# A change to a kernel

A Trainium2 kernel in raw Bass. Each change is traced through the code before it is run; then its result is given, and at the end why.

## The inputs

From the reference program:

~~~python
kernel_name = 'mk_seq_preln_d2_jaxref_r8_6e454f'
~~~

The reference program's inputs, by name, type and shape:

~~~text
L0_attn_x: float32 [8, 512, 128]
L0_attn_Wq: float32 [128, 128]
L0_attn_bq: float32 [128]
L0_attn_Wk: float32 [128, 128]
L0_attn_bk: float32 [128]
L0_attn_Wv: float32 [128, 128]
L0_attn_bv: float32 [128]
L0_attn_Wo: float32 [128, 128]
L0_attn_bo: float32 [128]
L0_attn_W1: float32 [128, 512]
L0_attn_b1: float32 [512]
L0_attn_W2: float32 [512, 128]
L0_attn_b2: float32 [128]
L0_attn_g1: float32 [128]
L0_attn_beta1: float32 [128]
L0_attn_g2: float32 [128]
L0_attn_beta2: float32 [128]
L0_ffn_Wr: float32 [128, 16]
L0_ffn_br: float32 [16]
L0_ffn_W1: float32 [16, 128, 512]
L0_ffn_b1: float32 [16, 512]
L0_ffn_W2: float32 [16, 512, 128]
L0_ffn_b2: float32 [16, 128]
L1_attn_w_qkv: float32 [384, 128]
L1_attn_b_qkv: float32 [384]
L1_attn_w1_write: float32 [64, 128]
L1_attn_w2_write: float32 [64, 128]
L1_attn_w1_read: float32 [64, 128]
L1_attn_w2_read: float32 [64, 128]
L1_attn_w_out: float32 [128, 128]
L1_attn_b_out: float32 [128]
L1_attn_decay_logits: float32 [16]
L1_attn_bias_scale: float32 [16]
L1_ffn_router_w: float32 [8, 128]
L1_ffn_w1: float32 [8, 512, 128]
L1_ffn_b1: float32 [8, 512]
L1_ffn_w2: float32 [8, 128, 512]
L1_ffn_b2: float32 [8, 128]
~~~

## The kernel

This version passes the check below. Parts that the changes do not touch are left out, as marked.

~~~python
from contextlib import ExitStack
import numpy as np
import concourse.bass as bass
from concourse import mybir
F32 = mybir.dt.float32
BF16 = mybir.dt.bfloat16
I32 = mybir.dt.int32
ALU = mybir.AluOpType
ACT = mybir.ActivationFunctionType
AX_X = mybir.AxisListType.X
P = 128
D = 128
B, S = 8, 512
T = S // P
H = 16
HD = D // H
QUAD = 4
F = 512
# ... lines 19 to 26 left out
CH = 2
CAP = TOK
ROW = D + 1
KR0 = STACK + 2
def sem(signal):
    return signal[0]
def per_turn(signal):
    return signal[1]
def turn(signal, i, n):
    return signal[0], i * signal[1] + (n + signal[2])
# ... lines 37 to 51 left out
def build(nc, ins, out):
    ctx = ExitStack()
    with ctx:
        def sb(name, shape, dt=F32):
            return ctx.enter_context(nc.sbuf_tensor(name, shape, dt))
        def dram(name, shape, dt):
            return nc.dram_tensor(name, shape, dt).ap()
        X = sb("X", [P, B * T, D])
# ... lines 60 to 63 left out
        XN = sb("XN", [P, T, D])
        YN = sb("YN", [P, T, D])
        YT = sb("YT", [P, S])
        stat = sb("stat", [P, T, 6])
        mv = sb("mv", [P, T, 2])
        ve = sb("ve", [P, T])
        rstd = sb("rstd", [P, T])
        common = dict(X=X, ident=ident, half=half, eps=eps, pad=pad, XN=XN, YN=YN, YT=YT, stat=stat, mv=mv, ve=ve, rstd=rstd)
# ... lines 72 to 86 left out
def load_inputs(nc, ins, c):
    loaded, made = c["loaded"], c["made"]
    with nc.Block() as block:
        @block.sync
        def _(sp):
            sp.dma_start(c["X"][:, :, :], ins["x"].rearrange("(n p) d -> p n d", p=P)).then_inc(loaded, 16)
# ... lines 93 to 103 left out
def norm_signals(sig, per):
    return {"stats": sig("norm_stats", T * per), "mean": sig("norm_mean", T * per),
            "eps_added": sig("norm_eps_added", per), "rstd": sig("norm_rstd", per), "out": sig("norm_out", T * per)}
def norm_measure(dve, c, norm, i, j, src):
    if j > 0:
        dve.wait_ge(*turn(norm["out"], i, j * T))
    for t in range(T):
        dve.bn_stats(c["stat"][:, t, :], src(t)).then_inc(sem(norm["stats"]), 1)
    dve.wait_ge(*turn(norm["stats"], i, (j + 1) * T))
    dve.memset(c["pad"][:, :], 0.0)
    for t in range(T):
# ... lines 115 to 120 stand in the diff
def norm_scale(dve, c, norm, i, j, dst, src):
    dve.wait_ge(*turn(norm["rstd"], i, j + 1))
# ... lines 123 to 128 stand in the diff
    sp.dma_start(parts_d[:, :, at:at + q1 - q0].rearrange("a p s -> p a s"), src[0:parts_d.shape[1], :, q0:q1]
                 ).then_inc(sem(signal), 16)
def stack_left(sp, stack, parts_d, signal, first):
    _, n, columns = stack.shape
    src = parts_d.rearrange("a (d h) s -> (a d) (h s)", h=H)[:, first * columns:(first + n) * columns]
    sp.dma_start(stack, src.unsqueeze(1).to_broadcast([src.shape[0], PARTS, n * columns])).then_inc(sem(signal), 16)
def stack_right(sp, stack, parts_d, signal, first):
    rows, n, columns = stack.shape
    src = parts_d.rearrange("b (d h) s -> d b (h s)", h=H)[:, :, first * columns:(first + n) * columns]
    for a in range(PARTS):
        at = a * rows // PARTS
        sp.dma_start(stack[at:at + rows // PARTS], src).then_inc(sem(signal), 16)
class Route:
    def __init__(self, nc, ctx, c, tag, E):
        def sb(name, shape, dt=F32):
            return ctx.enter_context(nc.sbuf_tensor(f"{tag}_{name}", shape, dt))
        self.nc, self.tag, self.E, self.first = nc, tag, E, tag == "L0"
        self.x, self.ident, self.eps, self.half = c["X"], c["ident"], c["eps"], c["half"]
# ... lines 147 to 151 left out
        self.mv = sb("rmv", [P, T, 2])
        self.ve = sb("rve", [P, T])
        self.rstd = sb("rrstd", [P, T])
        self.pad = sb("rpad", [P, 1])
        self.XN = sb("XN", [P, T, CH, ROW])
# ... lines 157 to 188 left out
    def signals(self, sig):
# ... lines 190 to 192 left out
        self.turned, self.copied, self.logits = sig("r_turned"), sig("r_copied"), sig("r_logits")
        self.steps, self.exped, self.ranked = sig("r_steps", self.STEPS), sig("r_exped"), sig("r_ranked")
        self.go = sig("r_go")
    def constants(self, pool, made):
        exact = dict(allow_small_or_imprecise_dtypes=True)
# ... lines 198 to 216 left out
    def tile_of(self, i, t):
        return self.x[:, bass.ds(i * T + t, 1), :].rearrange("p a d -> p (a d)")
    def take_stats(self, dve, i):
# ... lines 220 to 223 left out
        for t in range(T):
            dve.bn_aggr(self.mv[:, t, :], self.stat[:, t, :]).then_inc(sem(self.mean), 1)
    def root(self, pool, i):
        pool.wait_ge(*turn(self.mean, i, T))
        pool.tensor_tensor(self.ve[:, :], self.mv[:, :, 1], self.eps[:, :], ALU.add).then_inc(sem(self.eps_added), 1)
        pool.wait_ge(*turn(self.eps_added, i, 1))
        pool.tensor_tensor(self.rstd[:, :], self.ve[:, :], self.half[:, :], ALU.pow).then_inc(sem(self.rooted), 1)
    def scale(self, dve, i, ts, opening=False):
        if ts[0] == 0:
            dve.wait_ge(*turn(self.rooted, i, 1))
            dve.wait_ge(*turn(self.turned, i, 0))
            if not opening:
                dve.wait_ge(*turn((self.put, 16 * CH * T, 0), i, 0))
            dve.tensor_copy(self.XN[:, :, :, D:ROW].rearrange("p t k o -> p t (k o)").bitcast(I32),
                            self.dest[:, bass.ds(i * T, T), :]).then_inc(sem(self.scaled), 1)
        for t in ts:
            dve.tensor_scalar(self.XN[:, t, :, 0:D], over(self.tile_of(i, t), 1, CH), self.mv[:, t, 0:1],
                              self.rstd[:, t:t + 1], ALU.subtract, ALU.mult).then_inc(sem(self.scaled), 1)
    def turn_tokens(self, pe, i, bank):
        for t in range(T):
            last = pe.transpose(bank[:, t * P:(t + 1) * P], self.XN[:, t, 0, 0:D], self.ident[:, :])
        last.then_inc(sem(self.turned), 1)
    def copy_tokens(self, act, i, bank):
        act.wait_ge(*turn(self.turned, i, 1))
# ... lines 248 to 270 left out
    def choose(self, dve, i, part, bank):
# ... lines 272 to 277 left out
        at = bass.ds(i * T, T)
        top = [self.gate[:, k, at] if self.first else red[:, k, :] for k in range(CH)]
        def best(src, k, half):
            if half == 0:
                step(dve.tensor_reduce(top[k], src, AX_X, ALU.max))
                step(dve.tensor_tensor(eq, src, widen(top[k], E), ALU.is_equal))
# ... lines 284 to 334 left out
    def put_rows(self, pool, i):
# ... lines 336 to 338 left out
        for k in range(CH):
            for t in range(T):
                pool.indirect_dma_start(self.x_d, bass.IndirectOffsetOnAxis(self.place_i[:, k, t:t + 1], 0),
                                        self.XN[:, t, k, :], None).then_inc(self.put, 16)
def layer0_attention(nc, ins, c, r, expert_w1, expert_w2):
    with ExitStack() as ctx:
        def sb(name, shape, dt=F32):
            return ctx.enter_context(nc.sbuf_tensor(f"a_{name}", shape, dt))
        signals, flags = [], []
        def sig(name, per=1, start=1):
            signals.append((ctx.enter_context(nc.semaphore(f"a_{name}")), per, start))
            return signals[-1]
# ... lines 351 to 359 left out
        X, XN, YN, YT, ident = c["X"], c["XN"], c["YN"], c["YT"], c["ident"]
# ... lines 361 to 383 left out
        identb = sb("identb", [P, P], BF16)
        PT = w2_rows.rearrange("p (j k s) -> p j k s", k=2, s=S)
        pvs = sb("pvs", [P, S])
        rec = sb("rec", [P, T, QUAD])
        AT = sb("AT", [P, T, D])
        ATT = sb("ATT", [P, S])
        XB = sb("XB", [P, B * T, D])
        XA = sb("XA", [P, T, D])
        XC = sb("XC", [P, T, D])
        ZN = sb("ZN", [P, T, D])
        ZT = sb("ZT", [P, S])
# ... lines 395 to 400 stand in the diff
        PC = ctx.enter_context(nc.psum_tensor("a_PC", [P, S], F32))
        ST = ctx.enter_context(nc.psum_tensor("a_ST", [P, 2, S], F32))
        PV = ctx.enter_context(nc.psum_tensor("a_PV", [P, S], F32))
# ... lines 404 to 409 stand in the diff
        filled, maxed = sig("filled", LOGITS), sig("maxed", LOGITS, 3)
        at_turned, attT = sig("at_turned"), sig("attT")
        wo, resid = sig("wo"), sig("resid")
        z_turned, zT = sig("z_turned"), sig("zT")
        hidden, relu = sig("hidden", FC), sig("relu", FC)
        ffn, summed_up = sig("ffn"), sig("summed_up")
        summed, high, rest, mid, low = (sig(name, 2) for name in ("summed", "high", "rest", "mid", "low"))
        q_stored, k_stored = sig("q_stored", 16), sig("k_stored", 16)
        stacked = [sig(f"stacked{g}", 16 * (1 + PARTS)) for g in range(NQ)]
        mhigh, mlow, mturned, mset = sig("mhigh", NQ), sig("mlow", NQ), sig("mturned", NQ), sig("mset", NQ)
        mstacked = sig("mstacked", 32 * NQ, 33)
# ... lines 421 to 424 left out
        biased, biased2, added = sig("biased"), sig("biased2"), sig("added")
        r.signals(sig)
        r_made, blanked, cleared = flag("r_made"), flag("blanked"), flag("cleared")
        EARLY = {26: [("turned", 0)], 27: [("projected", 0)], 28: [("projected", 1)], 31: [("projected", 2)]}
# ... lines 429 to 435 left out
        def pieces(u, tail, n1, n2, routed):
            return ([(kind, -2, n) for kind, n in ROUTE.get(u, []) if routed]
                    + [(kind, -1, n) for kind, n in TAIL.get(u, []) if tail]
                    + [(kind, 1, n) for kind, n in LATE.get(u, []) if n1]
                    + [(kind, 2, n) for kind, n in EARLY.get(u, []) if n2])
        readers = {"turned": (yT, lambda n: 1), "projected": (lifted, lambda n: n + 1), "v": (vdone, lambda n: 1),
# ... lines 442 to 445 left out
        def order_of(tail, n1, n2, routed, before):
            uses = [use for u in range(UNITS) for use in pieces(u, tail, n1, n2, routed)]
            return dict(zip(uses, [before] + uses))
        FIRST = [("turned", 1, 0)] + [("projected", 1, n) for n in range(4)] + [("v", 1, 0)]
        SECOND = [use for u in range(UNITS) for use in pieces(u, False, False, True, False)]
        opening = dict(zip(FIRST + SECOND, [None] + FIRST + SECOND))
# ... lines 452 to 462 left out
        closing = dict(zip(LAST, [("ffn", -2, 1)] + LAST))
# ... lines 464 to 477 left out
        def _(sp):
# ... lines 479 to 523 left out
            def run(i, tail, n1, n2, routed, prev):
# ... lines 525 to 550 left out
        def _(pool):
# ... lines 552 to 570 left out
                pool.tensor_tensor(part[:, z, 2, :], rot[:, z, 1, :], part[:, z, 1, :], ALU.subtract
                                   ).then_inc(sem(low), 1)
            def bias_tokens(i):
                norm_wait(pool, norm, i, 0)
                pool.tensor_tensor(XB[:, bass.ds(i * T, T), :], XN[:, :, :], over(bo[:, :], 1, T), ALU.add
                                   ).then_inc(sem(biased), 1)
            def bias_more(i):
                pool.wait_ge(*turn(resid, i, 1))
                pool.wait_ge(*turn(added, i, 0))
                pool.tensor_tensor(XC[:, :, :], XA[:, :, :], over(b2[:, :], 1, T), ALU.add).then_inc(sem(biased2), 1)
            def add_up(i):
                pool.wait_ge(*turn(summed_up, i, 1))
# ... lines 583 to 597 stand in the diff
                    rest_of(i + 1, 0)
                    spin(i + 1, 1)
                    low_of(i + 1, 0)
                    rest_of(i + 1, 1)
# ... lines 602 to 612 stand in the diff
                    add_up(i - 1)
                if n2:
                    spin(i + 2, 0)
                if tail:
# ... lines 617 to 622 stand in the diff
            r.root(pool, B - 1)
            r.put_rows(pool, B - 1)
            pool.wait_ge(*turn(added, B, 0))
        @block.scalar
        def _(act):
            act.wait_ge(weights, block_weights)
            def evacuate(use, i):
                kind, batch, n = use
                b = i + batch
                if kind == "turned":
                    act.wait_ge(*turn(turned, b, 1))
                    act.wait_ge(*turn(valued, b, 0))
                    act.activation(YT[:, :], PC[:, :], ACT.Identity, scale=cols[:, 4:5], bias=cols[:, 5:6]
                                   ).then_inc(sem(yT), 1)
                elif kind == "projected":
                    act.wait_ge(*turn(projected, b, n + 1))
                    act.wait_ge(*turn(low, b, 0))
                    act.activation(rot[:, n // 2, n % 2, :], PC[:, :], ACT.Identity, bias=cols[:, n:n + 1]
                                   ).then_inc(sem(lifted), 1)
                elif kind == "at":
                    act.wait_ge(*turn(at_turned, b, 1))
                    act.activation(ATT[:, :], PC[:, :], ACT.Copy).then_inc(sem(attT), 1)
                elif kind == "r_turned":
                    r.copy_tokens(act, b, PC)
                elif kind == "z":
                    act.wait_ge(*turn(z_turned, b, 1))
                    act.activation(ZT[:, :], PC[:, :], ACT.Identity, scale=cols[:, 6:7], bias=cols[:, 7:8]
                                   ).then_inc(sem(zT), 1)
                elif kind == "hidden":
# ... lines 652 to 657 stand in the diff
                act.activation(part[:, z, 0, :], rot[:, z, 0, :], ACT.Copy).then_inc(sem(high), 1)
            def middle_part(z, b):
                act.wait_ge(*turn(rest, b, z + 1))
                act.activation(part[:, z, 1, :], rot[:, z, 1, :], ACT.Copy).then_inc(sem(mid), 1)
            def minus_max(i, g):
                act.wait_ge(*turn(mturned, i, g + 1))
                act.wait_ge(*turn(mstacked, i, 32 * (g - 1)))
                act.activation(less[:, g % 2, :], TB[0:2 * QUAD, :], ACT.Copy).then_inc(sem(mset), 1)
            def copy_values(i, g):
                act.wait_ge(*turn(pv, i, 2 * g + 2))
                act.wait_ge(*turn(pvturned, i, g))
# ... lines 669 to 683 left out
            def run(i, tail, n1, n2, routed, prev):
                for g in range(NQ):
                    for j in range(UQ):
                        u = UQ * g + j
                        for kk in range(2):
                            act.wait_ge(*turn(scored, i, 2 * u + kk + 1))
                            act.wait_ge(*turn(pv, i, 2 * g - 1 + j // QUAD))
                            act.activation(PT[:, j, kk, :], ST[:, kk, :], ACT.Exp).then_inc(sem(exped), 1)
                        if j == 5 and has_quad(g, 1, n1):
                            minus_max(*next_quad(i, g))
                        for use in pieces(u, tail, n1, n2, routed):
                            evacuate(use, i)
                        if routed and u == 6:
# ... lines 697 to 702 stand in the diff
                            middle_part(LATE_MIDS[u], i + 1)
                        if j == 2:
                            if g:
                                copy_values(i, g - 1)
                            elif tail:
                                copy_values(i - 1, NQ - 1)
                            if g == 0:
                                place_values(i)
            act.wait_ge(cleared, 16)
# ... lines 712 to 717 stand in the diff
        @block.vector
        def _(dve):
            dve.memset(V[:, :, :, :], 0.0).then_inc(vmade, 1)
            dve.tensor_copy(identb[:, :], ident[:, :]).then_inc(vmade, 1)
            dve.wait_ge(vmade, 2)
            dve.memset(V[:, :, :, HD:HD + 1], 1.0).then_inc(vmade, 1)
            dve.wait_ge(weights, block_weights)
            dve.wait_ge(vmade, 3)
            dve.wait_ge(r_made, r.MADE)
            def tile_of(rows, i, t):
                return rows[:, bass.ds(i * T + t, 1), :].rearrange("p a d -> p (a d)")
            def x_tile(i):
                return lambda t: tile_of(X, i, t)
            def measure(i, j):
                norm_measure(dve, c, norm, i, j, (lambda t: XN[:, t, :]) if j else x_tile(i))
            def scale(i, j):
                if j:
                    dve.wait_ge(*turn(turned, i, 0))
                    norm_scale(dve, c, norm, i, j, lambda t: YN[:, t, :], lambda t: XN[:, t, :])
                else:
                    dve.wait_ge(*turn(biased, i, 0))
                    norm_scale(dve, c, norm, i, j, lambda t: XN[:, t, :], x_tile(i))
                    norm_wait(dve, norm, i, 0)
            def values(i):
                dve.wait_ge(*turn(valued, i, 1))
                dve.wait_ge(*turn(vplaced, i, 0))
                dve.tensor_tensor(fresh[:, :, :], PC[:, :].rearrange("p (t d) -> p t d", d=D), over(bv[:, :], 1, T),
                                  ALU.add).then_inc(sem(vdone), 1)
            def residual(i):
                dve.wait_ge(*turn(wo, i, 1))
                dve.wait_ge(*turn(biased, i, 1))
                dve.wait_ge(*turn(biased2, i, 0))
                dve.tensor_tensor(XA[:, :, :], PC[:, :].rearrange("p (t d) -> p t d", d=D),
                                  XB[:, bass.ds(i * T, T), :], ALU.add).then_inc(sem(resid), 1)
# ... lines 752 to 760 stand in the diff
                dve.tensor_tensor(XC[:, :, :], PC[:, :].rearrange("p (t d) -> p t d", d=D),
                                  XC[:, :, :], ALU.add).then_inc(sem(summed_up), 1)
            def route_measure(i):
                dve.wait_ge(*turn(added, i, 1))
                dve.memset(r.pad[:, :], 0.0)
                r.take_stats(dve, i)
            def maximum(i, n):
                h, t = n // T, n % T
                dve.wait_ge(*turn(filled, i, n + 1))
                dve.tensor_reduce(M[:, t, h:h + 1], FB[n % BANKS][:, :], AX_X, ALU.max).then_inc(sem(maxed), 1)
            def part_max(i, g):
# ... lines 772 to 786 left out
            for i in range(2):
                for j in range(2):
                    measure(i, j)
                    scale(i, j)
# ... lines 791 to 797 left out
            def run(i, tail, n1, n2, routed, prev):
                for g in range(NQ):
                    for j in range(UQ):
                        u = UQ * g + j
                        if j == 4:
                            if g:
                                attend(i, g - 1)
                            elif tail:
                                attend(i - 1, NQ - 1)
                        if ahead(i, g, j, n1):
                            b, ns = ahead(i, g, j, n1)
                            for n in ns:
                                maximum(b, n)
                        if j == 3 and has_quad(g, 1, n1):
                            part_max(*next_quad(i, g))
                        if n1 and u == 12:
                            values(i + 1)
                        if tail and u == 8:
# ... lines 816 to 823 stand in the diff
                            r.choose(dve, i - 2, CHOICES[u], PC)
                        if tail and u == 29:
                            route_measure(i - 1)
                        if tail and u == 31:
                            r.scale(dve, i - 1, range(0, 2), opening=not routed)
                        if routed and u == 1:
# ... lines 830 to 841 stand in the diff
            r.choose(dve, B - 2, "a", PC)
            residual(B - 1)
# ... lines 844 to 850 stand in the diff
            route_measure(B - 1)
            r.scale(dve, B - 1, range(0, T))
            for part_of in "abcdefgh":
                r.choose(dve, B - 1, part_of, PC)
        @block.tensor
        def _(pe):
            pe.wait_ge(weights, block_weights)
            pe.wait_ge(vmade, 3)
            pe.wait_ge(r_made, r.MADE)
            def front(prev, use, i):
                if prev[use]:
                    kind, batch, n = prev[use]
                    pe.wait_ge(*turn(readers[kind][0], i + batch, readers[kind][1](n)))
            def piece(use, i, prev):
                kind, batch, n = use
                b = i + batch
                if kind == "turned":
                    norm_wait(pe, norm, b, 1)
                    front(prev, use, i)
                    for t in range(T):
                        last = pe.transpose(PC[:, t * P:(t + 1) * P], YN[:, t, :], ident[:, :])
                    last.then_inc(sem(turned), 1)
# ... lines 873 to 908 left out
                elif kind == "z":
                    norm_wait(pe, tail_norm, b, 0)
                    front(prev, use, i)
                    for t in range(T):
                        last = pe.transpose(PC[:, t * P:(t + 1) * P], ZN[:, t, :], ident[:, :])
                    last.then_inc(sem(z_turned), 1)
# ... lines 915 to 977 left out
            def run(i, tail, n1, n2, routed, prev):
                for g in range(NQ):
                    for j in range(UQ):
# ... lines 981 to 984 left out
                        if ahead(i, g, j, n1):
                            b, ns = ahead(i, g, j, n1)
                            for n in ns:
                                logits(b, n)
                        if j in (1, 2):
                            if g:
                                values(i, g - 1, j + 1)
                            elif tail:
# ... lines 993 to 995 left out
                        for use in pieces(u, tail, n1, n2, routed):
                            piece(use, i, prev)
                        if j == 3:
                            if g:
                                turn_values(i, g - 1)
                            elif tail:
# ... lines 1002 to 1014 left out
def layer1_attention(nc, ins, c):
    with ExitStack() as ctx:
        def sb(name, shape, dt=F32):
            return ctx.enter_context(nc.sbuf_tensor(f"c_{name}", shape, dt))
        signals, flags = [], []
        def sig(name, per=1, start=1):
            signals.append((ctx.enter_context(nc.semaphore(f"c_{name}")), per, start))
            return signals[-1]
# ... lines 1023 to 1030 left out
        X, XN, ident = c["X"], c["XN"], c["ident"]
# ... lines 1032 to 1041 left out
        bias = sb("bias", [P, H])
# ... lines 1043 to 1069 left out
        PT = sb("PT", [P, QUAD + 1, 2, S])
# ... lines 1071 to 1074 left out
        LQ = flat[:, 0:6 * LINES].rearrange("p (t n) -> p t n", n=LINES)
        LK = flat[:, 6 * LINES:(6 + T) * LINES].rearrange("p (t n) -> p t n", n=LINES)
# ... lines 1077 to 1079 left out
        ATT, XB = c["YT"], c["YN"]
# ... lines 1081 to 1097 left out
        norm = norm_signals(sig, 1)
        turned, xT = sig("turned"), sig("xT")
# ... lines 1100 to 1120 left out
        at_turned, attT, wo, biased, added = sig("at_turned"), sig("attT"), sig("wo"), sig("biased"), sig("added")
        NW = 10 + 1
        EARLY = {21: [("turned", 0)], 22: [("qk", 0)], 23: [("qk", 1)]}
        EARLY.update({24 + n: [("points", n)] for n in range(8)})
        LATE = {4: [("v", 0)]}
        LATE.update({10 + n: [("line", n)] for n in range(5)})
        TAIL = {1: [("at", 0)], 2: [("wo", 0)]}
        MIDS, LMIDS = {24: 0, 25: 1}, {12 + n: n for n in range(5)}
        def pieces(p, tail, n1, n2):
            return ([(kind, -1, n) for kind, n in TAIL.get(p, []) if tail]
                    + [(kind, 1, n) for kind, n in LATE.get(p, []) if n1]
                    + [(kind, 2, n) for kind, n in EARLY.get(p, []) if n2])
        readers = {"turned": (xT, lambda n: 1), "qk": (projected, lambda n: n + 1), "v": (vdone, lambda n: 1),
                   "points": (points, lambda n: n + 1), "line": (lraw, lambda n: n + 1), "at": (attT, lambda n: 1),
                   "wo": (added, lambda n: 1), "pv": (pvcopied, lambda n: n + 1)}
        def order_of(tail, n1, n2, before):
            uses = []
            for g in range(NQ):
                for s in range(SPOTS):
                    uses += pieces(SPOTS * g + s, tail, n1, n2)
                uses.append(("pv", 0, g))
            return dict(zip(uses, [before] + uses))
        OPEN = ([("turned", 1, 0)] + [("points", 1, n) for n in range(8)] + [("qk", 1, 0), ("qk", 1, 1), ("v", 1, 0)]
# ... lines 1144 to 1146 left out
        opening = dict(zip(OPEN, [None] * len(ROOMS) + OPEN))
        opening.update(zip(NEXT, [OPEN[-1]] + NEXT))
# ... lines 1149 to 1163 left out
        def _(sp):
# ... lines 1165 to 1171 left out
            sp.dma_start(bias[:, :], ins["c_bias"].partition_broadcast(P)).then_inc(weights, 16)
# ... lines 1173 to 1192 left out
            def store_lines(n):
# ... lines 1194 to 1196 left out
                for k, (dst, at, width) in enumerate(PIECES):
                    sp.wait_ge(*turn(lthird, n, k + 1))
                    store_parts_of(sp, dst, part[:, IN[k]], at, 0, width, stored[IN[k]])
# ... lines 1200 to 1233 left out
            def run(i, tail, n1, n2, prev):
# ... lines 1235 to 1263 left out
        def _(pool):
            prime(pool, signals)
            norm_root(pool, c, norm, 0, 0)
# ... lines 1267 to 1291 left out
            def bias_tokens(i):
                pool.wait_ge(*turn(added, i, 0))
                pool.tensor_tensor(XB[:, :, :], X[:, bass.ds(i * T, T), :], over(bo[:, :], 1, T), ALU.add
                                   ).then_inc(sem(biased), 1)
# ... lines 1296 to 1306 left out
            def prep(i, first=False):
                if not first:
                    norm_root(pool, c, norm, i, 0)
# ... lines 1310 to 1330 left out
                for n in range(NEWTON):
                    for k, (dst, a, b, op) in enumerate([(p, y, y, ALU.mult), (p, p, length[:, :, :], ALU.mult),
                                                         (p, p, three_halves[:, :, :], ALU.add), (y, y, p, ALU.mult)]):
                        pool.tensor_tensor(dst, a, b, op).then_inc(sem(newton), 1)
# ... lines 1335 to 1362 left out
        def _(act):
            def start_table():
                act.wait_ge(weights, 16 * NW)
                act.wait_ge(table_made, 1)
                act.activation(dec[:, 2, :], dec[:, 1, :], ACT.Exp, scale=-1.0).then_inc(table_made, 1)
                act.wait_ge(table_made, 2)
                act.activation(dec[:, 2, :], dec[:, 2, :], ACT.Ln, bias=1.0).then_inc(table_made, 1)
                act.wait_ge(table_made, 6)
                act.activation(DQ[:, :, :], expo[:, :, :], ACT.Exp).then_inc(table_made, 1)
            def fill_table(h):
                act.activation(table_of_decays[:, h, :], ramp[:, 0:P], ACT.Exp, scale=dec[:, 3, h:h + 1]).then_inc(table_made, 1)
            def evacuate(use, i, PV=PV):
                kind, batch, n = use
                b = i + batch
                if kind == "turned":
                    act.wait_ge(*turn(turned, b, 1))
                    act.wait_ge(*turn(valued, b, 0))
                    act.activation(XT[:, 1:S + 1], PV[:, :], ACT.Copy).then_inc(sem(xT), 1)
                elif kind == "qk":
                    act.wait_ge(*turn(made_qk, b, n + 1))
                    act.wait_ge(*turn(lrest, b, 0))
                    if n == 0:
                        act.activation(raw[:, 0, :], PV[:, :], ACT.Identity, scale=float(HD) ** -0.5, bias=qcol[:, 0:1]
                                       ).then_inc(sem(projected), 1)
                    else:
                        act.activation(raw[:, 1, :], PV[:, :], ACT.Identity, bias=cols[:, 1:2]).then_inc(sem(projected), 1)
# ... lines 1389 to 1424 left out
            for use in OPEN:
                evacuate(use, -1, bank_of[use])
                if use[0] == "turned":
# ... lines 1428 to 1446 left out
            def run(i, tail, n1, n2, prev):
                def spot(g, s):
                    p = SPOTS * g + s
                    for use in pieces(p, tail, n1, n2):
                        evacuate(use, i)
                    if n2 and p in MIDS:
# ... lines 1453 to 1473 left out
        def _(dve):
            norm_measure(dve, c, norm, 0, 0, lambda t: X[:, t, :])
# ... lines 1476 to 1482 left out
            norm_scale(dve, c, norm, 0, 0, lambda t: XN[:, t, :], lambda t: X[:, t, :])
# ... lines 1484 to 1493 left out
            def x_tile(i, t):
                return X[:, bass.ds(i * T + t, 1), :].rearrange("p a d -> p (a d)")
            def measure(i):
                norm_measure(dve, c, norm, i, 0, lambda t: x_tile(i, t))
            def scale(i):
                dve.wait_ge(*turn(turned, i, 0))
                norm_scale(dve, c, norm, i, 0, lambda t: XN[:, t, :], lambda t: x_tile(i, t))
# ... lines 1501 to 1516 left out
            def decay(i):
                dve.wait_ge(*turn(newton, i, 4 * NEWTON))
                rn = guess[:, :, :].rearrange("p z (t h) -> p z t h", t=T)
                dve.tensor_tensor(rn[:, 0], rn[:, 0], over(bias[:, :], 1, T), ALU.mult).then_inc(sem(root), 1)
# ... lines 1521 to 1540 left out
            def add_tokens(i):
                xb = X[:, bass.ds(i * T, T), :]
                dve.wait_ge(*turn(wo, i, 1))
                dve.wait_ge(*turn(biased, i, 1))
# ... lines 1545 to 1589 left out
            scale(1)
# ... lines 1591 to 1596 left out
            def run(i, tail, n1, n2, prev):
                for g in range(NQ):
                    if g:
                        attend(i, g - 1)
                    elif tail:
                        attend(i - 1, NQ - 1)
                    if g == 2 and n2:
                        measure(i + 2)
                    for j in range(1, QUAD):
# ... lines 1606 to 1608 left out
                        if (g, j) == (0, 1) and tail:
# ... lines 1610 to 1616 left out
                        if (g, j) == (2, 1) and n2:
                            scale(i + 2)
                        if (g, j) == (3, 3) and n2:
# ... lines 1620 to 1630 left out
        def _(pe):
# ... lines 1632 to 1635 left out
            def piece(use, i, prev, PV=PV):
                kind, batch, n = use
                b = i + batch
                if kind == "turned":
                    norm_wait(pe, norm, b, 0)
                    front(prev, use, i)
                    for t in range(T):
                        last = pe.transpose(PV[:, t * P:(t + 1) * P], XN[:, t, :], ident[:, :])
                    last.then_inc(sem(turned), 1)
# ... lines 1645 to 1668 left out
                elif kind == "line":
                    src, tiles = [(line[:, 0], range(T)), (line[:, 1], range(T)), (LK, range(T)), (LQ, range(T)),
# ... lines 1671 to 1676 left out
                    for k, t in enumerate(tiles):
                        last = pe.transpose(PV[0:LINES, k * P:(k + 1) * P], src[:, t, :], ident[:, :])
# ... lines 1679 to 1750 left out
            def values(i, g, kt, prev):
# ... lines 1752 to 1758 left out
                for j in range(QUAD):
                    if kt == 0:
                        src = PT[:, j, 0, :]
                    elif kt == 1:
                        src = PT[:, j, 1, 0:3 * P]
                    elif kt == 2:
                        src = PT[:, QUAD, j // 2, (j % 2) * 2 * P:(j % 2 + 1) * 2 * P]
                    else:
                        src = PT[:, j, 1, 3 * P:4 * P]
                    last = pe.matmul(PV[32 * j:32 * j + 32, kt * P:S], V[:, kt, QUAD * g + j, :], src,
# ... lines 1769 to 1777 left out
            for use in OPEN:
                piece(use, -1, opening, bank_of[use])
                if use[0] == "turned":
# ... lines 1781 to 1791 left out
            def run(i, tail, n1, n2, prev):
                def spot(g, s):
                    for use in pieces(SPOTS * g + s, tail, n1, n2):
                        piece(use, i, prev)
                for g in range(NQ):
                    for j in range(QUAD):
# ... lines 1798 to 1800 left out
                        elif j == 0 and tail:
# ... lines 1802 to 1820 left out
def expert_tiles(nc, ins, c, r, W1, W2, out):
    tag, E, first, NT = r.tag, r.E, r.first, r.NT
    func = ACT.Relu if first else ACT.Gelu
    with ExitStack() as ctx:
        def sb(name, shape, dt=F32):
            return ctx.enter_context(nc.sbuf_tensor(f"{tag}_{name}", shape, dt))
# ... lines 1827 to 1833 left out
        GB, WB, YB, MB = 6, 4, len(c[f"{tag}_scattered"]), 4
        assert NT <= P
        X, ident = c["X"], c["ident"]
# ... lines 1837 to 1870 left out
        def _(sp):
            sp.wait_ge(listing, 1)
            sp.wait_ge(r.put, 16 * CH * T * B)
            for n in range(NT):
# ... lines 1875 to 1878 left out
                sp.dma_start(xg[:, n % GB, :], x_d[bass.ds(at, P), :]).then_inc(gathered[n % GB], 16)
# ... lines 1880 to 1888 left out
            def write(i):
                sp.wait_ge(mixed2, T * (i + 1))
                sp.dma_start(rows[:, i * T:(i + 1) * T, :], X[:, i * T:(i + 1) * T, :]).then_inc(written, 16)
# ... lines 1892 to 1901 left out
        def _(pool):
            for n in range(NT):
                pool.wait_ge(di_set, n + 1)
                pool.wait_ge(y_set, n + 1)
                pool.indirect_dma_start(y_d, bass.IndirectOffsetOnAxis(di[:, n % YB:n % YB + 1], 0),
                                        ys[:, n % YB, :], None).then_inc(scattered[n % YB], 16)
        @block.scalar
        def _(act):
            for n in range(NT):
                after(act, y, n - 1)
                for f in range(FC):
# ... lines 1913 to 1916 left out
                    act.activation(hT[:, n % 2, f, :], PS[2 + 2 * (n % 2) + f // 2][:, (f % 2) * P:(f % 2 + 1) * P],
                                   func, bias=W1s[:, n % WB, F + f:F + f + 1]).then_inc(acted, 1)
        @block.vector
        def _(dve):
# ... lines 1921 to 1930 left out
            src, s = 0, 1
            while s < E:
                dst = 2 if src == 1 else 1
                step(dve.tensor_tensor(tiles[:, dst, E:], tiles[:, src, E:], tiles[:, src, E - s:E + E - s], ALU.add))
                src, s = dst, 2 * s
            L = E - 1
            step(dve.tensor_scalar(past[:, 0, 0:L], tiles[:, src, E:E + L], r.column[:, 0:1], None, ALU.is_le))
# ... lines 1938 to 1960 left out
            def set_weights(n):
# ... lines 1962 to 1964 left out
                dve.tensor_scalar(W1s[:, n % WB, :], W1[:, bass.ds(e, 1), :].rearrange("p a f -> p (a f)"), 1.0, None,
# ... lines 1966 to 1994 left out
            for i in range(B):
                dve.wait_ge(y_loaded[i % MB], 16 * CH * (i // MB + 1))
                for k, mixed in enumerate((mixed1, mixed2)):
                    if k:
                        dve.wait_ge(mixed1, T * (i + 1))
                    for t in range(T):
                        n = i * T + t
                        dve.scalar_tensor_tensor(X[:, n, :], got[:, i % MB, k, t, :], r.gate[:, k, n:n + 1], X[:, n, :],
# ... lines 2003 to 2005 left out
        def _(pe):
# ... lines 2007 to 2026 left out
            def second_product(n, e):
                pe.wait_ge(acted, FC * (n + 1))
                after(pe, y_set, n - 1)
                for f in range(FC):
                    last = pe.matmul(PS[6 + n % 2][:, 0:D], hT[:, n % 2, f, :],
                                     W2[:, bass.ds(e, 1), f, :].rearrange("p a d -> p (a d)"),
# ... lines 2033 to 2044 left out
def experts(nc, ins, c, tag, E, out):
    first = tag == "L0"
    func = ACT.Relu if first else ACT.Gelu
    with ExitStack() as ctx:
        def sb(name, shape, dt=F32):
            return ctx.enter_context(nc.sbuf_tensor(f"{tag}_{name}", shape, dt))
# ... lines 2051 to 2059 left out
        CH = 2
        CAP = TOK
        ROW = D + 1
        NT = CH * NG + E - 1
        XB, RB, GB, WB, YB, MB = len(c[f"{tag}_put"]), 2, 6, 4, len(c[f"{tag}_scattered"]), 4
        assert NT <= P
        X, ident = c["X"], c["ident"]
# ... lines 2067 to 2071 left out
        mv = sb("mv", [P, RB, T, 2])
        ve = sb("ve", [P, RB, T])
        rstd = sb("rstd", [P, RB, T])
        XN = sb("XN", [P, XB, T, CH, ROW])
# ... lines 2076 to 2119 left out
        turned, copied, logits = flag("turned"), flag("copied"), flag("logits")
# ... lines 2121 to 2137 left out
        def _(sp):
# ... lines 2139 to 2152 left out
            for n in range(NT):
# ... lines 2154 to 2157 left out
                sp.dma_start(xg[:, n % GB, :], x_d[bass.ds(at, P), :]).then_inc(gathered[n % GB], 16)
# ... lines 2159 to 2167 left out
            def write(i):
                sp.wait_ge(mixed2, T * (i + 1))
                sp.dma_start(rows[:, i * T:(i + 1) * T, :], X[:, i * T:(i + 1) * T, :]).then_inc(written, 16)
# ... lines 2171 to 2180 left out
        def _(pool):
            exact = dict(allow_small_or_imprecise_dtypes=True)
# ... lines 2183 to 2198 left out
            def root(i):
                pool.wait_ge(mean, T * (i + 1))
                after(pool, scaled, T * (i - RB + 1))
                pool.tensor_tensor(ve[:, i % RB, :], mv[:, i % RB, :, 1], c["eps"][:, :], ALU.add).then_inc(eps_added, 1)
                pool.wait_ge(eps_added, i + 1)
                pool.tensor_tensor(rstd[:, i % RB, :], ve[:, i % RB, :], c["half"][:, :], ALU.pow).then_inc(rooted, 1)
            def put_rows(i):
# ... lines 2206 to 2210 left out
                for k in range(CH):
                    for t in range(T):
                        pool.indirect_dma_start(x_d, bass.IndirectOffsetOnAxis(place_i[:, i % XB, k, t:t + 1], 0),
                                                XN[:, i % XB, t, k, :], None).then_inc(put[i % XB], 16)
# ... lines 2215 to 2220 left out
            for n in range(NT):
                pool.wait_ge(di_set, n + 1)
                pool.wait_ge(y_set, n + 1)
                pool.indirect_dma_start(y_d, bass.IndirectOffsetOnAxis(di[:, n % YB:n % YB + 1], 0),
                                        ys[:, n % YB, :], None).then_inc(scattered[n % YB], 16)
        @block.scalar
        def _(act):
            def copy_tokens(i):
                act.wait_ge(turned, i + 1)
# ... lines 2230 to 2242 left out
            for n in range(NT):
                after(act, y, n - 1)
                for f in range(FC):
# ... lines 2246 to 2249 left out
                    act.activation(hT[:, n % 2, f, :], PS[2 + 2 * (n % 2) + f // 2][:, (f % 2) * P:(f % 2 + 1) * P],
                                   func, bias=W1s[:, n % WB, F + f:F + f + 1]).then_inc(acted, 1)
        @block.vector
        def _(dve):
# ... lines 2254 to 2258 left out
            def measure(i):
                after(dve, mean, T * i)
                after(dve, scaled, T * (i - RB + 1))
                for t in range(T):
                    dve.bn_stats(stat[:, t, :], X[:, i * T + t, :]).then_inc(stats, 1)
                dve.wait_ge(stats, T * (i + 1))
                dve.memset(c["pad"][:, :], 0.0)
                for t in range(T):
                    dve.bn_aggr(mv[:, i % RB, t, :], stat[:, t, :]).then_inc(mean, 1)
            def scale(i):
                dve.wait_ge(rooted, i + 1)
                if i >= XB:
                    dve.wait_ge(turned, i - XB + 1)
                    dve.wait_ge(put[i % XB], 16 * CH * T * (i // XB))
                else:
                    dve.wait_ge(made, 5)
                for t in range(T):
                    dve.tensor_scalar(XN[:, i % XB, t, :, 0:D], over(X[:, i * T + t, :], 1, CH),
                                      mv[:, i % RB, t, 0:1], rstd[:, i % RB, t:t + 1], ALU.subtract, ALU.mult
                                      ).then_inc(scaled, 1)
                dve.tensor_copy(XN[:, i % XB, :, :, D:ROW].rearrange("p t k o -> p t (k o)").bitcast(I32), dest[:, i * T:(i + 1) * T, :]).then_inc(tagged, 1)
            def best(src, most, dst):
                step(dve.tensor_reduce(most, src, AX_X, ALU.max))
                step(dve.tensor_tensor(eq[:, :, :], src, widen(most, E), ALU.is_equal))
                step(dve.tensor_tensor(eq[:, :, :], eq[:, :, :], desc[:, :, :], ALU.mult))
                step(dve.tensor_reduce(red[:, 3, :], eq[:, :, :], AX_X, ALU.max))
                step(dve.tensor_tensor(dst, desc[:, :, :], widen(red[:, 3, :], E), ALU.is_equal))
# ... lines 2286 to 2335 left out
            scale(0)
            for i in range(B):
                if i + 1 < B:
                    scale(i + 1)
# ... lines 2340 to 2347 left out
            src, s = 0, 1
            while s < E:
                dst = 2 if src == 1 else 1
                step(dve.tensor_tensor(tiles[:, dst, E:], tiles[:, src, E:], tiles[:, src, E - s:E + E - s], ALU.add))
                src, s = dst, 2 * s
            L = E - 1
            step(dve.tensor_scalar(past[:, 0, 0:L], tiles[:, src, E:E + L], column[:, 0:1], None, ALU.is_le))
# ... lines 2355 to 2377 left out
            def set_weights(n):
# ... lines 2379 to 2381 left out
                dve.tensor_scalar(W1s[:, n % WB, :], W1[:, bass.ds(e, 1), :].rearrange("p a f -> p (a f)"), 1.0, None,
# ... lines 2383 to 2411 left out
            for i in range(B):
                dve.wait_ge(y_loaded[i % MB], 16 * CH * (i // MB + 1))
                for k, mixed in enumerate((mixed1, mixed2)):
                    if k:
                        dve.wait_ge(mixed1, T * (i + 1))
                    for t in range(T):
                        n = i * T + t
                        dve.scalar_tensor_tensor(X[:, n, :], got[:, i % MB, k, t, :], gate[:, k, n:n + 1], X[:, n, :],
# ... lines 2420 to 2422 left out
        def _(pe):
            pe.wait_ge(wr_loaded, 16)
            def turn_batch(i):
                pe.wait_ge(scaled, T * (i + 1))
                after(pe, copied, i - RB + 1)
                for t in range(T):
                    last = pe.transpose(PS[i % RB][:, t * P:(t + 1) * P], XN[:, i % XB, t, 0, 0:D], ident[:, :])
                last.then_inc(turned, 1)
# ... lines 2431 to 2479 left out
            def second_product(n, e):
                pe.wait_ge(acted, FC * (n + 1))
                after(pe, y_set, n - 1)
                for f in range(FC):
                    last = pe.matmul(PS[6 + n % 2][:, 0:D], hT[:, n % 2, f, :],
                                     W2[:, bass.ds(e, 1), f, :].rearrange("p a d -> p (a d)"),
# ... lines 2486 to 2501 left out
def rotary():
# ... lines 2503 to 2507 left out
    scale = f(1.0) / np.sqrt(f(HD))
    turned = np.arange(D).reshape(H, HD).T.reshape(-1)
    return np.ascontiguousarray(np.stack([cos * scale, sin * scale, cos, sin])[:, turned].astype(f))
def lay_out(v):
    turned = np.arange(D).reshape(H, HD).T.reshape(-1)
    swap = turned ^ 1
# ... lines 2514 to 2517 left out
    for n in "qk":
        g["W" + n] = np.asarray(v["L0_attn_W" + n])[:, turned]
        g[f"W{n}s"] = np.asarray(v["L0_attn_W" + n])[:, swap]
    bq, bk = np.asarray(v["L0_attn_bq"]), np.asarray(v["L0_attn_bk"])
    g["acols"] = np.concatenate([col(bq[turned]), col(bq[swap]), col(bk[turned]), col(bk[swap]), col(v["L0_attn_g1"]),
# ... lines 2523 to 2537 left out
    order = np.concatenate([turned, D + turned, np.arange(2 * D, 3 * D)])
# ... lines 2539 to 2547 left out
    g["c_cols"] = np.stack([bqkv[0:D][turned], bqkv[D:2 * D][turned]], axis=1)
# ... lines 2549 to 2564 left out
~~~

## The check

Each version is built for the chip and then run in the instruction-level simulator with its race detector on. The run must end, and the outputs must be finite and agree with the reference within bounds. A version can fail by a data race, a semaphore race, a deadlock, NaN or inf, wrong values, a read of memory that it has not written, or a refusal by the build. The simulator fills memory that was never written with NaN and refuses most reads of bytes that still belong to an earlier tile. The race detector takes semaphore waits and drains, with what follows from them, as order. Queue order serves between TensorE's matmuls and transposes, except in the row-tile case below; on another engine it does not order a compute instruction's write after an earlier compute instruction's read, whatever the distance. It also counts as data races, when nothing orders them, two engines on one PSUM bank and 32-partition quadrant, reads included; two matmuls from different row tiles of one tiling mode into one bank and quadrant; and two Pool instructions in which different Q7 cores both read or both write the same 16 partitions, the cores being counted from each operand's start partition. A wait on an engine's compute instruction covers its earlier compute instructions. Most reads of SBUF or PSUM bytes last written under another tensor's name are refused, padding included.

## Change 1, to the kernel above

~~~diff
--- before.py
+++ after.py
@@ -115,6 +115,7 @@
         dve.bn_aggr(c["mv"][:, t, :], c["stat"][:, t, :]).then_inc(sem(norm["mean"]), 1)
 def norm_root(pool, c, norm, i, j):
     pool.wait_ge(*turn(norm["mean"], i, (j + 1) * T))
+    pool.wait_ge(*turn(norm["out"], i, j * T))
     pool.tensor_tensor(c["ve"][:, :], c["mv"][:, :, 1], c["eps"][:, :], ALU.add).then_inc(sem(norm["eps_added"]), 1)
     pool.wait_ge(*turn(norm["eps_added"], i, j + 1))
     pool.tensor_tensor(c["rstd"][:, :], c["ve"][:, :], c["half"][:, :], ALU.pow).then_inc(sem(norm["rstd"]), 1)
@@ -123,6 +124,16 @@
     for t in range(T):
         dve.tensor_scalar(dst(t), src(t), c["mv"][:, t, 0:1], c["rstd"][:, t:t + 1],
                           ALU.subtract, ALU.mult).then_inc(sem(norm["out"]), 1)
+def norm_shift(pool, c, norm, i, j):
+    pool.tensor_scalar(c["ns"][:, :], c["mv"][:, :, 0], -1.0, None, ALU.mult).then_inc(sem(norm["negated"]), 1)
+    pool.wait_ge(*turn(norm["negated"], i, j + 1))
+    pool.wait_ge(*turn(norm["rstd"], i, j + 1))
+    pool.tensor_tensor(c["ns"][:, :], c["ns"][:, :], c["rstd"][:, :], ALU.mult).then_inc(sem(norm["shift"]), 1)
+def norm_apply(act, c, norm, i, j, dst, src):
+    act.wait_ge(*turn(norm["shift"], i, j + 1))
+    for t in range(T):
+        act.activation(dst(t), src(t), ACT.Identity, scale=c["rstd"][:, t:t + 1], bias=c["ns"][:, t:t + 1]
+                       ).then_inc(sem(norm["out"]), 1)
 def norm_wait(eng, norm, i, j):
     eng.wait_ge(*turn(norm["out"], i, (j + 1) * T))
 def store_parts_of(sp, parts_d, src, at, q0, q1, signal):
@@ -395,6 +406,7 @@
         hT = sb("hT", [P, FC, S])
         tail_c = {name: sb(f"t{name}", list(c[name].shape)) for name in ("stat", "mv", "ve", "rstd", "pad")}
         tail_c["eps"], tail_c["half"] = c["eps"], c["half"]
+        tail_c["ns"] = sb("tns", [P, T])
         q_d = nc.dram_tensor("a_q", [PARTS, P, S], BF16).ap()
         k_d = nc.dram_tensor("a_k", [PARTS, P, S], BF16).ap()
         FB = [ctx.enter_context(nc.psum_tensor(f"a_F{n}", [P, S], F32)) for n in range(BANKS)]
@@ -404,6 +416,9 @@
         TB = ctx.enter_context(nc.psum_tensor("a_TB", [P, S], F32))
         weights, const, vmade = flag("weights"), flag("const"), flag("vmade")
         norm, tail_norm = norm_signals(sig, 2), norm_signals(lambda name, per: sig("t" + name, per), 1)
+        norm.update(negated=sig("norm_negated", 2), shift=sig("norm_shift", 2))
+        tail_norm.update(negated=sig("tnorm_negated"), shift=sig("tnorm_shift"))
+        c = dict(c, ns=sb("ns", [P, T]))
         turned, yT = sig("turned"), sig("yT")
         projected, lifted, spun = sig("projected", 4), sig("lifted", 4), sig("spun", 4)
         valued, vdone, vplaced = sig("valued"), sig("vdone"), sig("vplaced")
@@ -583,15 +598,19 @@
                 xb = X[:, bass.ds(i * T, T), :]
                 pool.tensor_tensor(xb, xb, XC[:, :, :], ALU.add).then_inc(sem(added), 1)
             norm_root(pool, c, norm, 0, 0)
+            norm_shift(pool, c, norm, 0, 0)
             bias_tokens(0)
             norm_root(pool, c, norm, 0, 1)
+            norm_shift(pool, c, norm, 0, 1)
             for z in range(2):
                 spin(0, z)
                 rest_of(0, z)
                 low_of(0, z)
             norm_root(pool, c, norm, 1, 0)
+            norm_shift(pool, c, norm, 1, 0)
             bias_tokens(1)
             norm_root(pool, c, norm, 1, 1)
+            norm_shift(pool, c, norm, 1, 1)
             spin(1, 0)
             def run(i, tail, n1, n2, routed, prev):
                 if n1:
@@ -602,11 +621,14 @@
                     low_of(i + 1, 1)
                 if tail:
                     norm_root(pool, tail_c, tail_norm, i - 1, 0)
+                    norm_shift(pool, tail_c, tail_norm, i - 1, 0)
                     bias_more(i - 1)
                 if n2:
                     norm_root(pool, c, norm, i + 2, 0)
+                    norm_shift(pool, c, norm, i + 2, 0)
                     bias_tokens(i + 2)
                     norm_root(pool, c, norm, i + 2, 1)
+                    norm_shift(pool, c, norm, i + 2, 1)
                 if routed:
                     r.put_rows(pool, i - 2)
                 if tail:
@@ -617,6 +639,7 @@
                     r.root(pool, i - 1)
             turns(pool, run)
             norm_root(pool, tail_c, tail_norm, B - 1, 0)
+            norm_shift(pool, tail_c, tail_norm, B - 1, 0)
             bias_more(B - 1)
             r.put_rows(pool, B - 2)
             add_up(B - 1)
@@ -652,6 +675,17 @@
                     act.wait_ge(*turn(hidden, b, n + 1))
                     act.wait_ge(*turn(ffn, b, 0))
                     act.activation(hT[:, n, :], PC[:, :], ACT.Relu, bias=b1c[:, n:n + 1]).then_inc(sem(relu), 1)
+            def tail_scale(i):
+                act.wait_ge(*turn(z_turned, i, 0))
+                norm_apply(act, tail_c, tail_norm, i, 0, lambda t: ZN[:, t, :], lambda t: XA[:, t, :])
+            def scale(i, j):
+                if j:
+                    act.wait_ge(*turn(turned, i, 0))
+                    norm_apply(act, c, norm, i, j, lambda t: YN[:, t, :], lambda t: XN[:, t, :])
+                else:
+                    act.wait_ge(*turn(biased, i, 0))
+                    norm_apply(act, c, norm, i, j, lambda t: XN[:, t, :],
+                               lambda t: X[:, bass.ds(i * T + t, 1), :].rearrange("p a d -> p (a d)"))
             def high_part(z, b):
                 act.wait_ge(*turn(summed, b, z + 1))
                 act.wait_ge(*turn((q_stored, k_stored)[z], b, 0))
@@ -697,6 +731,12 @@
                             r.exponentials(act, i - 2)
                         if n2 and u in HIGHS:
                             high_part(HIGHS[u], i + 2)
+                        if tail and u == 11:
+                            tail_scale(i - 1)
+                        if n2 and u == 18:
+                            scale(i + 2, 0)
+                        if n2 and u == 23:
+                            scale(i + 2, 1)
                         if n1 and u in LATE_HIGHS:
                             high_part(LATE_HIGHS[u], i + 1)
                         if n1 and u in LATE_MIDS:
@@ -712,6 +752,8 @@
             turns(act, run)
             copy_values(B - 1, NQ - 1)
             for use in LAST:
+                if use[0] == "z":
+                    tail_scale(B - 1)
                 evacuate(use, B)
                 if use[0] == "r_logits":
                     r.exponentials(act, B + use[1])
@@ -752,9 +794,6 @@
             def tail_measure(i):
                 dve.wait_ge(*turn(resid, i, 1))
                 norm_measure(dve, tail_c, tail_norm, i, 0, lambda t: XA[:, t, :])
-            def tail_scale(i):
-                dve.wait_ge(*turn(z_turned, i, 0))
-                norm_scale(dve, tail_c, tail_norm, i, 0, lambda t: ZN[:, t, :], lambda t: XA[:, t, :])
             def sum_up(i):
                 dve.wait_ge(*turn(ffn, i, 1))
                 dve.wait_ge(*turn(biased2, i, 1))
@@ -816,8 +855,6 @@
                             residual(i - 1)
                         if tail and u == 9:
                             tail_measure(i - 1)
-                        if tail and u == 10:
-                            tail_scale(i - 1)
                         if tail and u == 24:
                             sum_up(i - 1)
                         if routed and u in CHOICES:
@@ -830,12 +867,8 @@
                             r.scale(dve, i - 2, range(2, T))
                         if n2 and u == 16:
                             measure(i + 2, 0)
-                        if n2 and u == 18:
-                            scale(i + 2, 0)
                         if n2 and u == 21:
                             measure(i + 2, 1)
-                        if n2 and u == 23:
-                            scale(i + 2, 1)
             turns(dve, run)
             r.scale(dve, B - 2, range(2, T))
             attend(B - 1, NQ - 1)
@@ -844,7 +877,6 @@
             tail_measure(B - 1)
             for part_of in "bcd":
                 r.choose(dve, B - 2, part_of, PC)
-            tail_scale(B - 1)
             for part_of in "efgh":
                 r.choose(dve, B - 2, part_of, PC)
             sum_up(B - 1)
~~~

### Trace

1. Hunks in order.
 - `norm_root`: adds a Pool wait on `norm["out"]` at (i, j*T). It serves layer 0, its tail and layer 1.
 - New `norm_shift` (Pool): reads `mv[:, :, 0]`, writes `ns`, then `ns*rstd`; signals `negated`, `shift`. New `norm_apply` (ACT): reads `rstd`, `ns`, increments `out`.
 - New SBUF `tns` and `ns`, each [P, T]; four new semaphores; `c` is rebound with `ns`.
 - Pool: a `norm_shift` follows each layer-0 `norm_root`, in the opening, in `run` and at the end.
 - ACT: `tail_scale` at u 11, `scale(i+2, 0)` at 18, `scale(i+2, 1)` at 23, and a tail call before "z" in `LAST`.
 - DVE: `tail_scale` is removed at u 10 and at the end; `scale(i+2, *)` is removed at 18 and 23. The opening `for i in range(2): for j in range(2): measure(i, j); scale(i, j)` stays, with DVE's own `scale`.

2. Legality and first writes. `pool.tensor_scalar(..., -1.0, None, ALU.mult)` works in SBUF only, with fp32 tensors. The ACT calls take [P, 1] scale and bias from SBUF, which the Trainium skill lists as allowed pointer operands (ScalarE: Activation LUTs). `ns` is written by the negation before the second operation reads it, and `norm_apply` waits on `shift`. `tns` follows the same lines. The two tiles add 32 bytes per partition. The new `sig` calls append to `signals`, and the printed `prime(pool, signals)` shows the priming pattern; layer 0's own call is not among the printed lines.

3. Can the new wait in `norm_root` stall? For (0, 0) it asks for no outputs past the start value. For (0, 1) it asks for T = 4, from DVE's `scale(0, 0)`, which needs only `rstd(0, 0)`. For (1, 0) it asks for 8. For (2, 0) it asks for 16, all from the opening. In layer 1, per is T, and root i needs 4i outputs, which the earlier `scale` calls supply. It always looks backwards, so it cannot form a cycle by itself.

4. Pool's own reuse. `norm_shift(0, 0)` ends with a multiply that reads `rstd` and has no wait behind it. Could `norm_root(0, 1)` overwrite `rstd` while it reads? Before `pow`, Pool runs `pool.wait_ge(*turn(norm["eps_added"], i, j + 1))`, on an instruction issued later than that multiply, and such a wait covers earlier ones. The same wait covers the reuse of `ns`. `ve` was read by the `pow`, whose `rstd` increment `norm_shift` awaits. Those three are ordered.

5. `mv` in the opening, batch 0. Its new reader is Pool's `tensor_scalar(c["ns"], c["mv"][:, :, 0], ...)`; its next writer is DVE's `bn_aggr` in `measure(0, 1)`. Which wait puts the write after the read?
 - Pool issues: eps add; wait `eps_added`; `pow`, which increments `rstd`; negation, which reads `mv` and increments `negated`; waits; multiply, which increments `shift`; `bias_tokens(0)`.
 - DVE, `scale(0, 0)`: waits on `biased` at (0, 0), which is only the start value; `norm_scale` waits on `rstd` (0, 1), four `tensor_scalar` operations raise `out` by 4, then `norm_wait(dve, norm, i, 0)`.
 - DVE, `measure(0, 1)`: waits on `out` at (0, 4), issues four `bn_stats`, waits for `stats` at 8, does the `pad` memset, then `bn_aggr` writes `c["mv"][:, t, :]`, both columns.
 
 Of the Pool events listed here, DVE has observed only `rstd`, from the `pow`. The negation is issued after the `pow`, so waiting on the `pow` says nothing about it. The `out` count is raised by DVE itself here, and DVE never waits on `negated` or `shift`.

6. Could another edge close this? `biased` would cover the negation, as `bias_tokens(0)` is issued after `norm_shift(0, 0)` on Pool. DVE first asks for a nonzero `biased` in `scale(1, 0)`, at (1, 0), which comes after `measure(0, 1)`. The startup waits of DVE precede the `mean` increments that even let Pool begin. The old code was closed at this point: its only Pool read of `mv` was the eps add, ahead of the `pow`. So the negation's read and the `bn_aggr` write have no order.

7. The next opening trip: `measure(1, 0)` has j = 0, so `norm_measure` skips its wait on `out`. It rewrites `mv` after DVE's `scale(0, 1)`, which waited on `rstd(0, 1)` but not on the negation of (0, 1). This is a second instance of the same gap. `measure(1, 1)` against the negation of (1, 0) is a third: `scale(1, 0)` waits for `biased(1, 0)`, which reaches only the bias of batch 0.

8. Middle trips, where ACT scales. At i = 0, `measure(2, 0)` at u 16 follows `values(1)` at u 12. With batch 1 scaled by DVE, is the negation of (1, 1) covered? Any Pool compute instruction issued after it, on which a later wait rests, covers it; the pieces feeding `run` depend on `spin(1, 0)`, issued after it, though parts of that chain are left out. From batch 2 on, `out` comes from ACT after `wait_ge(shift)`. `measure(2, 1)` waits for `out(2, T)`, and that reaches `shift` and the earlier negation. For `measure(3, 0)`, `values(2)` waits on `valued`; the PE issues it after the "turned" piece, whose `norm_wait(pe, norm, b, 1)` needs ACT's output and therefore `shift`.

9. ACT data reuse. `XN` rewritten at u 18 was read by Pool (`biased` is awaited), by DVE's `bn_stats` (reached through `shift` and `mean`) and by ACT's own j = 1 scaling (reached through `norm_root`'s wait on `out`). `YN` is guarded by `turned`, `ZN` by `z_turned`. `XA` is rewritten by the next `residual`, which DVE issues after `sum_up`, whose `ffn` wait follows the z transpose and the tail outputs.

10. Deadlock at u 11? ACT runs `pieces(u, ...)` before `tail_scale`, so a "z" at u 11 or earlier would stall. The `TAIL` table is left out, so that stays undecided. In `LAST`, `tail_scale(B - 1)` precedes the "z" evacuation, and DVE's `tail_measure(B - 1)` is already issued ahead of choices b to d.

11. Weighing. The opening race on `mv` is structural: the pair is unordered on every schedule, and is met in batch 0 before the main loop. In time the short negation probably beats DVE's longer sequence, so values would likely stay right, but the detector counts order and not timing. The forecast is a data race between Pool's negation reading `mv` and DVE's `bn_aggr` writing it.

Verdict before the run: it fails with a data race (chance of passing: 6 in 100).

### Result

The version failed with a data race.

~~~text
RaceCondition: Single-core race (core 0)
WRITE(mv) without proper synchronization with prior op READ(mv) which is Pool instruction #28, but this WRITE is only synchronized with Pool instructions through #27.
Prior Instruction I-619 :  PL TensorScalarPtr out=[dt.float32@a_ns_set:[[4, 128], [1, 4]]] in=[dt.float32@mv_set:[[8, 128], [2, 4]], -1] op0=AluOpType.mult reverse0=False op1=AluOpType.bypass reverse1=False apply_transpose=False is_tensor_scalar_addr=False is_scalar_tensor_tensor=False is_tensor_tensor_scan=False negate_second_output=False  update:S[a_norm_negated]++1
Current Instruction I-3572 : DVE BNStatsAggregate out=[dt.float32@mv_set:[[8, 128], [1, 2]]] in=[dt.float32@stat_set:[[24, 128], [1, 6]]]  update:S[a_norm_mean]++1
~~~

## Trying a fix

Steps 5 and 6 found it: Pool #28 is the negation reading `mv` and raising `a_norm_negated`, while DVE `bn_aggr` is ordered only through #27, the `pow`. Step 7 names the sibling gaps. A wait on `negated` in layer 0's `measure` supplies the order without touching layer 1 or the covered tail.

~~~diff
--- before.py
+++ after.py
@@ -772,4 +772,5 @@
                 return lambda t: tile_of(X, i, t)
             def measure(i, j):
+                dve.wait_ge(*turn(norm["negated"], i, j))
                 norm_measure(dve, c, norm, i, j, (lambda t: XN[:, t, :]) if j else x_tile(i))
             def scale(i, j):
~~~

Before (i, j) exactly 2i + j negations have been issued, so the wait reaches Pool's last read of `mv` in the opening and in `run`. It looks backwards only, and the next negation follows this measure's `mean`, so it brings neither a cycle nor an uncounted increment. The main risk is a second fault hidden so far: ACT's `tail_scale` at u 11 may stand in a cycle with Pool work or a "z" piece whose tables are left out. Chance of passing: 72 in 100.

The patched version passed the check.

The run confirms the patch and finds no deadlock from the ACT scaling at u 11. The patched version was not run on a chip. It cures the fault: DVE now waits for the last negation before it rewrites `mv`. The wait stands ahead of `bn_stats`, which does not touch `mv`, so the opening gives up that overlap; placed before `bn_aggr` it would serve too. No run tested the gaps of step 7 one by one. That the tail needs no such wait rests partly on left-out lines.

## Why change 1 failed

The deciding rule comes from the check: between engines, semaphore waits and drains, with what follows from them, count as order, and a wait on an engine's compute instruction covers that instruction and its earlier compute instructions, not its later ones. Before the change, Pool's only read of `mv` was the eps add ahead of the `pow`, so DVE's wait on `rstd` covered it.

The Trainium skill (The Big Picture) calls unsynchronised concurrent access to the same memory a real hazard. On a chip, a late negation could read the next statistics. How often that would happen is not run.

The trace in hindsight. The forecast of a data race was right, and step 5 decided it; step 6 rightly excluded `biased` as another edge.

Step 8 rested partly on left-out lines between `spin(1, 0)` and `run`, and step 10 left the place of "z" in `TAIL` open. The patched version keeps that ACT placement and completes, so no deadlock arises from it, and the builder accepts the new Pool and ACT operations of step 2. The second and third gaps in step 7 were not reported separately; the wait in `measure` covers both. Step 11's guess that the negation wins in time is not run on a chip.

To carry over. When a change adds a read of a shared buffer on one engine after the instruction whose semaphore the buffer's next writer waits on, check that the writer waits, directly or through a chain of waits, on a compute instruction or a drain that the reading engine issued at or after the new read. When the scaling that raises a count moves between engines, check which engine raises it in the opening too.
